# A change to a kernel

A Trainium2 kernel in raw Bass. Each change is traced through the code before it is run; then its result is given, and at the end why.

## The inputs

From the reference program:

~~~python
kernel_name = 'mk_metaformer_d1_conv_nchw256_r4_a75ec5'
_drawn_inputs = setup_inputs
def setup_inputs(seed: int=0):
    np.random.seed(seed)
    _w = jnp.asarray
    def _rec_inputs():
        import jax
        import jax.numpy as jnp
        _gk = jax.random.key(seed)
        x = 7.22e-05 + 1 * jax.random.normal(jax.random.fold_in(_gk, 1), (8, 64, 16, 16), jnp.float32)
        return x
    x = _rec_inputs()
    def _L0_conv_setup():
        import jax, jax.numpy as jnp
        import numpy as np
        key = jax.random.key(seed)
        ks = jax.random.split(key, 7)
        B, C, H, W = (8, 64, 16, 16)
        Ck, Cv, Co = (32, 32, 64)
        s = lambda fan_in: 1.0 / np.sqrt(fan_in)
        return {'x': jax.random.normal(ks[0], (B, C, H, W), dtype=jnp.float32), 'w_kq': jax.random.normal(ks[1], (Ck, C), dtype=jnp.float32) * s(C), 'b_kq': jax.random.normal(ks[2], (Ck,), dtype=jnp.float32) * s(C), 'w_v': jax.random.normal(ks[3], (Cv, C), dtype=jnp.float32) * s(C), 'b_v': jax.random.normal(ks[4], (Cv,), dtype=jnp.float32) * s(C), 'w_o': jax.random.normal(ks[5], (Co, Cv), dtype=jnp.float32) * s(Cv), 'b_o': jax.random.normal(ks[6], (Co,), dtype=jnp.float32) * s(Cv)}
    _L0_conv_all = _L0_conv_setup()
    _L0_conv_in = {k: v for k, v in _L0_conv_all.items() if k in ('w_kq', 'b_kq', 'w_v', 'b_v', 'w_o', 'b_o')}
    del _L0_conv_all
    def _L0_ffn_setup():
        import jax, jax.numpy as jnp
        import numpy as np
        N_EXPERTS = 8
        TOP_K = 2
        key = jax.random.key(seed)
        ks = jax.random.split(key, 5)
        B, T, C, E, H = (8, 512, 64, 8, 682)
        scale = 1.0 / np.sqrt(C)
        return {'x': jax.random.normal(ks[0], (B, T, C), dtype=jnp.float32), 'router_w': jax.random.normal(ks[1], (E, C), dtype=jnp.float32) * scale, 'w1': jax.random.normal(ks[2], (E, H, C), dtype=jnp.float32) * scale, 'w2': jax.random.normal(ks[3], (E, C, H), dtype=jnp.float32) * (1.0 / np.sqrt(H)), 'w3': jax.random.normal(ks[4], (E, H, C), dtype=jnp.float32) * scale}
    _L0_ffn_all = _L0_ffn_setup()
    _L0_ffn_in = {k: v for k, v in _L0_ffn_all.items() if k in ('router_w', 'w1', 'w2', 'w3')}
    del _L0_ffn_all
    return {'x': x, 'L0_conv_w_kq': _L0_conv_in['w_kq'], 'L0_conv_b_kq': _L0_conv_in['b_kq'], 'L0_conv_w_v': _L0_conv_in['w_v'], 'L0_conv_b_v': _L0_conv_in['b_v'], 'L0_conv_w_o': _L0_conv_in['w_o'], 'L0_conv_b_o': _L0_conv_in['b_o'], 'L0_ffn_router_w': _L0_ffn_in['router_w'], 'L0_ffn_w1': _L0_ffn_in['w1'], 'L0_ffn_w2': _L0_ffn_in['w2'], 'L0_ffn_w3': _L0_ffn_in['w3']}
def setup_inputs(seed=0):
    import zlib
    import numpy as np
    out = dict(_drawn_inputs(seed))
    spreads = {}
    factors = {'L0_conv_b_kq': 4.796}
    for name, (base, spread) in spreads.items():
        noise = np.random.default_rng([zlib.crc32(name.encode()), seed]).standard_normal(out[name].shape)
        drawn = base * np.exp(spread * noise) if base else spread * noise
        out[name] = jnp.asarray(drawn.astype(out[name].dtype))
    for name, factor in factors.items():
        out[name] = (out[name] * factor).astype(out[name].dtype)
    return out
~~~

## The kernel

This version passes the check below. Parts that the changes do not touch are left out, as marked.

~~~python
from contextlib import ExitStack
import concourse.bass as bass
from concourse import mybir
F32 = mybir.dt.float32
F32R = mybir.dt.float32r
ALU = mybir.AluOpType
ACT = mybir.ActivationFunctionType
AX = mybir.AxisListType
B, C, N = 8, 64, 256
CK = 32
E, H = 8, 682
P = 128
TILES = B * N // P
BLK = 512
NBLK = B * N // BLK
TPB = BLK // P
BPB = BLK // N
PAIRS = E // 2
CHUNKS = -(-2 * H // P)
SEAM = H // P
SLOTS = SEAM + 1
PW = CHUNKS * P
STEPS = PAIRS * CHUNKS
LAG = 4
# ... lines 25 to 31 stand in the diff
        def sem(name):
            return ctx.enter_context(nc.semaphore(name))
# ... lines 34 to 41 stand in the diff
        w3_raw = sb("w3_raw", [P, 2, PW])
        w2_raw = sb("w2_raw", [P, 2, 2 * SLOTS, C])
# ... lines 44 to 75 stand in the diff
        expo = sb("expo", [P, TILES, E])
        picked = sb("picked", [P, TILES, E])
        gates = sb("gates", [P, TILES, 2, E], F32R)
        gate_stage = sb("gate_stage", [P, TPB, 2 * E])
        gateT = sb("gateT", [2 * E, BLK], F32R)
        act_sb = sb("act_sb", [P, 2, BLK])
        hid = sb("hid", [P, RING, BLK])
        hid_hi = sb("hid_hi", [P, RING, BLK], F32R)
        hid_lo = sb("hid_lo", [P, RING, BLK], F32R)
# ... lines 85 to 90 stand in the diff
        consts_loaded = sem("consts_loaded")
        raw_loaded = [sem("raw_loaded0"), sem("raw_loaded1")]
        stored = sem("stored")
        consts_made = sem("consts_made")
        pool_step = sem("pool_step")
        dve_step = sem("dve_step")
        dve_consts = sem("dve_consts")
# ... lines 98 to 112 stand in the diff
        tn_ready = sem("tn_ready")
        tnT_done = sem("tnT_done")
        hi_ready, lo_ready = sem("t_hi_ready"), sem("t_lo_ready")
        tT_done, tT_copied = sem("tT_done"), sem("tT_copied")
        logits_done, logits_copied = sem("logits_done"), sem("logits_copied")
# ... lines 118 to 127 left out
        gateT_done = sem("gateT_done")
        bank6_read = sem("bank6_read")
        spread_done, spread_copied = sem("spread_done"), sem("spread_copied")
# ... lines 131 to 139 stand in the diff
        def cols(k):
            return slice(BLK * k, BLK * (k + 1))
# ... lines 142 to 158 left out
        def run_blocks(eng, tick):
# ... lines 160 to 164 left out
            for place in range(ROT, STEPS + TAIL):
                tick(NBLK - 1, place, first=False, tail=place >= STEPS)
        block = ctx.enter_context(nc.Block())
        @block.sync
        def _(sp):
# ... lines 170 to 177 stand in the diff
                    sp.dma_start(router_raw[C:P, :], router_t).then_inc(consts_loaded, 16)
            for q in range(PAIRS):
                r = q % 2
                if q >= 2:
                    sp.wait_ge(w_lo_made, 3 * (q - 1))
                for raw, src in ((w1_raw, w1_t), (w3_raw, w3_t)):
                    for half in range(2):
                        sp.dma_start(raw[C * half:C * half + C, r, :], src[:, q, :]).then_inc(raw_loaded[r], 16)
                sp.dma_start(w2_raw[:, r, :, :], w2_t[:, q, :, :]).then_inc(raw_loaded[r], 16)
            with sp.Fori(0, NBLK - 1) as blk:
                sp.wait_ge(bank6_read, blk * 2 + 3)
                sp.dma_start(out[:, bass.ds(blk * BPB, BPB), :],
                             tT[:, bass.ds(blk * BLK, BLK)].rearrange("c (b n) -> c b n", n=N)).then_inc(stored, 16)
            sp.wait_ge(bank6_read, 2 * NBLK)
            sp.dma_start(out[:, BPB * (NBLK - 1):, :],
                         tT[:, cols(NBLK - 1)].rearrange("c (b n) -> c b n", n=N)).then_inc(stored, 16)
            sp.wait_ge(stored, 16 * NBLK)
        @block.gpsimd
# ... lines 196 to 218 stand in the diff
                    nc.gpsimd.tensor_tensor(lo, raw[C:P, r, :], lo.bitcast(F32), ALU.subtract).then_inc(w_lo_made, 1)
                pool.wait_ge(w_hi_made, 3 * q + 3)
                pool.wait_ge(w_lo_made, 3 * q + 2)
# ... lines 222 to 232 stand in the diff
                    return
                n = step_no(base, place)
                pool.wait_ge(hid_hi_made, n + 1)
                if not (first and place < RING):
                    pool.wait_ge(hid_used, n - RING + 1)
                nc.gpsimd.tensor_tensor(hid_lo[:, s % RING, :], hid[:, s % RING, :],
                                        hid_hi[:, s % RING, :].bitcast(F32), ALU.subtract).then_inc(hid_lo_pool, 1)
# ... lines 240 to 255 stand in the diff
                    act.wait_ge(probsT_done, b - 1)
# ... lines 257 to 273 stand in the diff
                nc.scalar.copy(w1_split[:, q, :], w1_raw[:, r, :]).then_inc(w_hi_made, 1)
# ... lines 275 to 295 stand in the diff
                s = place % STEPS
                n = step_no(base, place)
                if not tail:
                    act.wait_ge(h1_done, n + 1)
                    if not (first and place < 2):
                        act.wait_ge(hid_done, n - 1)
                    nc.scalar.activation(act_sb[:, s % 2, :], H1_BANK[s % 2][:], ACT.Silu).then_inc(silu_done, 1)
                if place >= 1 and place <= STEPS or not tail and not (first and place == 0):
# ... lines 304 to 307 left out
                    nc.scalar.copy(hid_hi[:, r, :], hid[:, r, :]).then_inc(hid_hi_made, 1)
                if s in SPREAD_COPY_AT and not tail:
# ... lines 310 to 314 left out
                    nc.scalar.copy(gate_b[:, e % 2, :], bank[7][:]).then_inc(spread_copied, 1)
            run_blocks(act, tick)
        @block.vector
        def _(dve):
            steps = [0]
            def chain(ins):
# ... lines 321 to 420 stand in the diff
            chain(nc.vector.tensor_reduce(top, logits[:], AX.X, ALU.max))
            nc.vector.tensor_tensor(picked[:], logits[:], per_e(top), ALU.subtract).then_inc(shifted, 1)
            other = logits[:].unsqueeze(2).to_broadcast([P, TILES, E, E])
            own = logits[:].unsqueeze(3).to_broadcast([P, TILES, E, E])
            nc.vector.tensor_tensor(cmp_gt, other, own, ALU.is_gt).then_inc(dve_step, 1)
            chain(nc.vector.tensor_tensor(cmp_eq, other, own, ALU.is_equal))
            steps[0] += 1
            dve.wait_ge(dve_step, steps[0])
# ... lines 429 to 435 left out
            nc.vector.tensor_reduce(chosen, picked[:], AX.X, ALU.add).then_inc(dve_step, 1)
# ... lines 437 to 443 left out
            nc.vector.tensor_tensor(gates[:, :, 1, :], picked[:], gates[:, :, 0, :].bitcast(F32),
                                    ALU.subtract).then_inc(gates_ready, 1)
            dve.wait_ge(gates_ready, 1)
            def tick(base, place, first, tail):
# ... lines 448 to 463 left out
                if s == 2 and not tail:
                    dve.wait_ge(gateT_done, base + blk + 1)
                    if not first:
                        dve.wait_ge(spread_done, (base + blk) * E)
                    nc.vector.tensor_copy(gateT[:], bank[6][0:2 * E, :]).then_inc(bank6_read, 1)
# ... lines 469 to 476 left out
                if s in GATE_AT:
                    e, late = GATE_AT[s]
                    of = blk - late
                    if of >= 0 and not (tail and of > 0):
# ... lines 481 to 483 left out
                        if e == 0:
                            if not first:
                                dve.wait_ge(fold_done, base + of)
                            nc.vector.tensor_tensor(acc[:], Y_BANK[e % 2][:], gate_b[:, e % 2, :],
                                                    ALU.mult).then_inc(y_gated, 1)
                        else:
                            nc.vector.tensor_tensor(gated[:], Y_BANK[e % 2][:], gate_b[:, e % 2, :],
                                                    ALU.mult).then_inc(y_gated, 1)
                            dve.wait_ge(y_gated, ee + 1)
                            if e > 1:
                                dve.wait_ge(acc_added, (base + of) * (E - 1) + e - 1)
                            nc.vector.tensor_tensor(acc[:], acc[:], gated[:], ALU.add).then_inc(acc_added, 1)
                if s == RESULT_AT and not first and not (tail and blk == 0):
                    dve.wait_ge(fold_done, base + blk)
                    res = tT[:, bass.ds((base + blk - 1) * BLK, BLK)]
                    nc.vector.tensor_tensor(res, bank[6][0:C, :], res, ALU.add).then_inc(bank6_read, 1)
            run_blocks(dve, tick)
# ... lines 501 to 608 stand in the diff
                q, j = divmod(s, CHUNKS)
                if place < STEPS and j == 0 and (first or base is NBLK - 1 or True):
                    pe.wait_ge(w_hi_made, 3 * (q + 1))
                    pe.wait_ge(w_lo_made, 3 * (q + 1))
                own = bass.ds((base + blk) * BLK, BLK)
                for split, banks, freed, done in ((w1_split, H1_BANK, silu_done, h1_done),
# ... lines 615 to 619 left out
                    nc.tensor.matmul(banks[s % 2][:], w, t_lo[:, own], start=False, stop=True).then_inc(done, 1)
            def down(base, place, first):
# ... lines 622 to 626 left out
                for side, slot in slots:
                    if slot == 0 and not (first and q == 0):
                        pe.wait_ge(y_gated, (base + blk) * E + 2 * q + side - 1)
                    w = w2_split[:, 2 * SLOTS * q + SLOTS * side + slot, :, :]
                    nc.tensor.matmul(Y_BANK[side][:], w, hid_hi[:, s % RING, :], start=(slot == 0), stop=False)
                    ins = nc.tensor.matmul(Y_BANK[side][:], w, hid_lo[:, s % RING, :], start=False,
                                           stop=(slot == SEAM))
                ins.then_inc(hid_used, 1)
            def tick(base, place, first, tail):
# ... lines 636 to 638 left out
                if s == 1 and not tail:
# ... lines 640 to 642 left out
                    for t in range(TPB):
                        ins = nc.tensor.transpose(bank[6][0:2 * E, P * t:P * (t + 1)], gate_stage[:, t, :], ident[:])
                    ins.then_inc(gateT_done, 1)
                if s in SPREAD_AT and not tail:
                    e = SPREAD_AT[s]
                    ee = base * E + blk * E + e
                    if e == 0:
                        pe.wait_ge(bank6_read, 1 if first else (base + blk) * 2)
                    if not (first and e == 0):
                        pe.wait_ge(spread_copied, ee)
                    nc.tensor.matmul(bank[7][:], pick_gate[:, e, :], gateT[:], start=True,
                                     stop=True).then_inc(spread_done, 1)
                if place >= LAG and (not tail or place - LAG < STEPS):
                    down(base, place - LAG, first)
                if s == FOLD_AT and not first and not (tail and blk == 0):
# ... lines 658 to 666 stand in the diff
    from concourse.bass_utils import run_bass_kernel_spmd
    a = {k: np.asarray(v) for k, v in inputs.items()}
    def experts(w):
        w = w.reshape(PAIRS, 2 * H, C).transpose(2, 0, 1)
        return np.concatenate([w, np.zeros((C, PAIRS, PW - 2 * H), w.dtype)], axis=2)
    w2 = np.zeros((PAIRS, 2, SLOTS * P, C), a["L0_ffn_w2"].dtype)
    rows = a["L0_ffn_w2"].transpose(0, 2, 1).reshape(PAIRS, 2, H, C)
    w2[:, 0, 0:H] = rows[:, 0]
    at = H - SEAM * P
# ... lines 676 to 683 stand in the diff
        "w1_t": experts(a["L0_ffn_w1"]),
        "w3_t": experts(a["L0_ffn_w3"]),
        "w2_t": w2.reshape(PAIRS, 2 * SLOTS, P, C).transpose(2, 0, 1, 3),
# ... lines 687 to 694 left out
~~~

## The check

Each version is built for the chip and then run in the instruction-level simulator with its race detector on. The run must end, and the outputs must be finite and agree with the reference within bounds. A version can fail by a data race, a semaphore race, a deadlock, NaN or inf, wrong values, a read of memory that it has not written, or a refusal by the build. The simulator fills memory that was never written with NaN and refuses most reads of bytes that still belong to an earlier tile.

## Change 1, to the kernel above

~~~diff
--- before.py
+++ after.py
@@ -25,7 +25,7 @@
 RING = 4
 ROT = 16
 DVE_LO = [s for s in range(STEPS) if s % 4 == 3]
-def metaformer(nc, x_tok, wk_aug, wv_aug, wo_t, b_o, router_t, w1_t, w3_t, w2_t, out):
+def metaformer(nc, x_tok, wk_t, b_kq, w_v, b_v, wo_t, b_o, router_t, w1_t, w3_t, w2_t, out):
     with ExitStack() as ctx:
         def sb(name, shape, dt=F32):
             return ctx.enter_context(nc.sbuf_tensor(name, shape, dt))
@@ -34,8 +34,8 @@
         bank = [ctx.enter_context(nc.psum_tensor(f"bank{i}", [P, BLK], F32)) for i in range(8)]
         ident = sb("ident", [P, P])
         earlier = sb("earlier", [P, E, E])
-        neg_half = sb("neg_half", [P, TPB])
-        last_row = sb("last_row", [1, C + 1])
+        neg_half = sb("neg_half", [P, TILES])
+        ones_row = sb("ones_row", [1, P])
         pick_gate = sb("pick_gate", [2 * E, E, P], F32R)
         fold = sb("fold", [P, C])
         w1_raw = sb("w1_raw", [P, 2, PW])
@@ -44,32 +44,33 @@
         w1_split = sb("w1_split", [P, PAIRS, PW], F32R)
         w3_split = sb("w3_split", [P, PAIRS, PW], F32R)
         w2_split = sb("w2_split", [P, PAIRS * 2 * SLOTS, 2, C], F32R)
-        wk = sb("wk", [C + 1, CK])
-        wv = sb("wv", [CK, C + 1])
+        wk_raw = sb("wk_raw", [P, CK])
+        wk = sb("wk", [P, CK], F32R)
+        bk = sb("bk", [CK, 1])
+        wv = sb("wv", [CK, 2, C])
+        bv = sb("bv", [CK, 1])
         wo = sb("wo", [CK, C])
         bo = sb("bo", [1, C])
-        wu = sb("wu", [C + 1, C + 1])
+        wu = sb("wu", [P, C], F32R)
         router_raw = sb("router_raw", [P, E])
         router = sb("router", [P, E], F32R)
         x_sb = sb("x_sb", [P, TILES, C])
-        xn = sb("xn", [P, TILES, C])
+        x_bias = sb("x_bias", [P, TILES, C])
         t_sb = sb("t_sb", [P, TILES, C])
         tn = sb("tn", [P, 2, TPB, 2, C])
-        cent = sb("cent", [P, TPB, C])
-        sq = sb("sq", [P, TPB, C])
-        mean = sb("mean", [P, TPB])
-        ssq = sb("ssq", [P, TPB])
+        cent = sb("cent", [P, TILES, C])
+        sq = sb("sq", [P, TILES, C])
+        mean = sb("mean", [P, TILES])
+        ssq = sb("ssq", [P, TILES])
         var = sb("var", [P, 2, TILES])
         rstd = sb("rstd", [P, 2, TILES])
-        xT = sb("xT", [C + 1, 2, BLK])
-        kq = sb("kq", [CK, 2, BLK])
         t_hi = sb("t_hi", [P, NBLK * BLK], F32R)
         t_lo = sb("t_lo", [P, NBLK * BLK], F32R)
         tT = sb("tT", [C, NBLK * BLK])
-        u_sb = sb("u_sb", [P, TILES, C + 1])
+        u_hi = sb("u_hi", [P, TILES, C + 2], F32R)
+        u_lo = sb("u_lo", [P, TILES, C + 2], F32R)
         neg_max = sb("neg_max", [P, B, 2])
-        probs = sb("probs", [P, 2, 2, N])
-        probsT = sb("probsT", [P, 2, 2, N])
+        bias = sb("bias", [P, C])
         inv_sum = sb("inv_sum", [P, B, 2])
         logits = sb("logits", [P, TILES, E])
         small = sb("small", [P, 5, TILES])
@@ -85,6 +86,13 @@
         gate_b = sb("gate_b", [P, 2, BLK])
         gated = sb("gated", [P, BLK])
         acc = sb("acc", [P, BLK])
+        x_hi = t_hi[:].rearrange("p (k n) -> p k n", n=BLK)
+        x_lo = t_lo[:].rearrange("p (k n) -> p k n", n=BLK)
+        probs = act_sb[:].rearrange("p r (i n) -> p r i n", n=N)
+        probsT_hi = hid_hi[:, 0:2, :].rearrange("p r (j n) -> p r j n", n=N)
+        probsT_lo = hid_lo[:, 0:2, :].rearrange("p r (j n) -> p r j n", n=N)
+        kq_hi, kq_lo = hid_hi[0:CK, 2:4, :], hid_lo[0:CK, 2:4, :]
+        xn = hid[:].rearrange("p r (t h c) -> p (r t) h c", h=2, c=C)
         cmp_gt = hid[:, 0:2, :].rearrange("p a (t e f) -> p (a t) e f", e=E, f=E)
         cmp_eq = hid[:, 2:4, :].rearrange("p a (t e f) -> p (a t) e f", e=E, f=E)
         x_loaded = [sem(f"x_loaded{k}") for k in range(NBLK)]
@@ -98,15 +106,16 @@
         var_ready = sem("var_ready")
         rstd_ready = sem("rstd_ready")
         xn_ready = sem("xn_ready")
-        xT_done, xT_copied = sem("xT_done"), sem("xT_copied")
-        kq_done, kq_copied = sem("kq_done"), sem("kq_copied")
-        u_done, u_copied = sem("u_done"), sem("u_copied")
-        wu_done, wu_copied = sem("wu_done"), sem("wu_copied")
+        xT_done, x_hi_ready, x_lo_ready = sem("xT_done"), sem("x_hi_ready"), sem("x_lo_ready")
+        kq_done, kq_hi_ready, kq_lo_ready = sem("kq_done"), sem("kq_hi_ready"), sem("kq_lo_ready")
+        u_done, u_hi_ready, u_lo_ready = sem("u_done"), sem("u_hi_ready"), sem("u_lo_ready")
+        wu_done, bias_done, bias_added = sem("wu_done"), sem("bias_done"), sem("bias_added")
+        bias_copied = sem("bias_copied")
         sim_done = sem("sim_done")
         max_ready = sem("max_ready")
         probs_ready = sem("probs_ready")
         probsT_done = sem("probsT_done")
-        probsT_copied = [sem("probsT_copied_dve"), sem("probsT_copied_act")]
+        probsT_hi_ready, probsT_lo_ready = sem("probsT_hi_ready"), sem("probsT_lo_ready")
         attn_done = sem("attn_done")
         sum_inverted = sem("sum_inverted")
         t_ready = sem("t_ready")
@@ -131,9 +140,10 @@
         y_gated = sem("y_gated")
         acc_added = sem("acc_added")
         fold_done = sem("fold_done")
-        S_BANK, PT_BANK, O_BANK = bank[0:2], bank[2:4], bank[4:6]
+        S_BANK, PT_BANK, O_BANK, U_BANK = bank[0:2], bank[2:4], bank[4], bank[5]
+        T_BANK, K_BANK = bank[6], bank[7]
         H1_BANK, H3_BANK, Y_BANK = bank[0:2], bank[2:4], bank[4:6]
-        CONST_DMAS = 6
+        CONST_DMAS = 10
         RAW_DMAS = 5
         def tiles(k):
             return slice(TPB * k, TPB * (k + 1))
@@ -170,8 +180,12 @@
             for k in range(NBLK):
                 sp.dma_start(x_sb[:, tiles(k), :], x_tok[:, tiles(k), :]).then_inc(x_loaded[k], 16)
                 if k == 0:
-                    sp.dma_start(wk[:], wk_aug).then_inc(consts_loaded, 16)
-                    sp.dma_start(wv[:], wv_aug).then_inc(consts_loaded, 16)
+                    sp.dma_start(wk_raw[0:C, :], wk_t).then_inc(consts_loaded, 16)
+                    sp.dma_start(wk_raw[C:P, :], wk_t).then_inc(consts_loaded, 16)
+                    sp.dma_start(bk[:], b_kq).then_inc(consts_loaded, 16)
+                    sp.dma_start(wv[:, 0, :], w_v).then_inc(consts_loaded, 16)
+                    sp.dma_start(wv[:, 1, :], w_v).then_inc(consts_loaded, 16)
+                    sp.dma_start(bv[:], b_v).then_inc(consts_loaded, 16)
                     sp.dma_start(wo[:], wo_t).then_inc(consts_loaded, 16)
                     sp.dma_start(bo[:], b_o).then_inc(consts_loaded, 16)
                     sp.dma_start(router_raw[0:C, :], router_t).then_inc(consts_loaded, 16)
@@ -196,23 +210,21 @@
         def _(pool):
             nc.gpsimd.memset(ident[:], 0.0).then_inc(pool_step, 1)
             nc.gpsimd.memset(earlier[:], 1.0).then_inc(pool_step, 1)
-            nc.gpsimd.memset(last_row[:], 0.0).then_inc(pool_step, 1)
             nc.gpsimd.memset(neg_half[:], -0.5).then_inc(consts_made, 1)
-            pool.wait_ge(pool_step, 3)
+            pool.wait_ge(pool_step, 2)
             nc.gpsimd.affine_select(out=ident[:], in_=ident[:], compare_op=ALU.not_equal, fill=1.0, base=0,
                                     pattern=[[-1, P]], channel_multiplier=1).then_inc(consts_made, 1)
             nc.gpsimd.affine_select(out=earlier[:], in_=earlier[:], compare_op=ALU.is_gt, fill=0.0, base=0,
                                     pattern=[[1, E], [-1, E]], channel_multiplier=0).then_inc(consts_made, 1)
-            nc.gpsimd.memset(last_row[:, C:C + 1], 1.0).then_inc(consts_made, 1)
-            def inverse_deviation(norm, k):
-                n = norm * TPB + 0
-                pool.wait_ge(var_ready, ORDER.index((norm, k)) + 1)
-                nc.gpsimd.tensor_tensor(rstd[:, norm, tiles(k)], var[:, norm, tiles(k)], neg_half[:, 0:TPB],
+            def inverse_deviation(n, norm, own):
+                pool.wait_ge(var_ready, n + 1)
+                nc.gpsimd.tensor_tensor(rstd[:, norm, own], var[:, norm, own], neg_half[:, own],
                                         ALU.pow).then_inc(rstd_ready, 1)
             def split_low(q):
                 r = q % 2
                 pool.wait_ge(raw_loaded[r], 16 * RAW_DMAS * (q // 2 + 1))
-                pool.wait_ge(rstd_ready, ORDER.index((1, q)) + 1)
+                pool.wait_ge(rstd_ready, 3 + q)
+                pool.wait_ge(bias_added, 1)
                 for i, (raw, split) in enumerate(((w1_raw, w1_split), (w3_raw, w3_split))):
                     pool.wait_ge(w_hi_made, 3 * q + i + 1)
                     lo = split[C:P, q, :]
@@ -222,11 +234,15 @@
                 part = slice(2 * SLOTS * q, 2 * SLOTS * (q + 1))
                 nc.gpsimd.tensor_tensor(w2_split[:, part, 1, :], w2_raw[:, r, :, :],
                                         w2_split[:, part, 0, :].bitcast(F32), ALU.subtract).then_inc(w_lo_made, 1)
-            pool.wait_ge(consts_made, 4)
-            for i, (norm, k) in enumerate(ORDER):
-                inverse_deviation(norm, k)
-                if norm:
-                    split_low(k)
+            pool.wait_ge(consts_made, 3)
+            inverse_deviation(0, 0, tiles(0))
+            inverse_deviation(1, 0, slice(TPB, TILES))
+            pool.wait_ge(bias_copied, 1)
+            nc.gpsimd.tensor_tensor(x_bias[:], x_sb[:], bias[:].unsqueeze(1).to_broadcast([P, TILES, C]),
+                                    ALU.add).then_inc(bias_added, 1)
+            for k in range(NBLK):
+                inverse_deviation(2 + k, 1, tiles(k))
+                split_low(k)
             def tick(base, place, first, tail):
                 s = place % STEPS
                 if s in DVE_LO or tail:
@@ -240,16 +256,19 @@
             run_blocks(pool, tick)
         @block.scalar
         def _(act):
-            def xT_copy(k):
+            def x_high(k):
                 act.wait_ge(xT_done, k + 1)
-                if k >= 2:
-                    act.wait_ge(u_done, k - 1)
-                nc.scalar.copy(xT[0:C, k % 2, :], bank[6][0:C, :]).then_inc(xT_copied, 1)
-            def kq_copy(k):
+                nc.scalar.copy(x_hi[:, k, :], T_BANK[:]).then_inc(x_hi_ready, 1)
+            def kq_high(k):
                 act.wait_ge(kq_done, k + 1)
                 if k >= 2:
                     act.wait_ge(sim_done, BPB * (k - 1))
-                nc.scalar.copy(kq[:, k % 2, :], bank[7][0:CK, :]).then_inc(kq_copied, 1)
+                nc.scalar.activation(kq_hi[:, k % 2, :], K_BANK[0:CK, :], ACT.Identity,
+                                     bias=bk[:]).then_inc(kq_hi_ready, 1)
+            def u_high(k):
+                act.wait_ge(u_done, k + 1)
+                nc.scalar.copy(u_hi[:, tiles(k), 0:C],
+                               U_BANK[:, 0:TPB * C].rearrange("p (t c) -> p t c", c=C)).then_inc(u_hi_ready, 1)
             def exponentials(b):
                 act.wait_ge(max_ready, b + 1)
                 if b >= 2:
@@ -257,17 +276,17 @@
                 for i in range(2):
                     nc.scalar.activation(probs[:, b % 2, i, :], S_BANK[b % 2][:, N * i:N * (i + 1)], ACT.Exp,
                                          bias=neg_max[:, b, i:i + 1]).then_inc(probs_ready, 1)
-            def probsT_copy(b):
+            def probsT_high(b):
                 act.wait_ge(probsT_done, b + 1)
                 if b >= 2:
                     act.wait_ge(attn_done, b - 1)
-                nc.scalar.copy(probsT[:, b % 2, :, :], PT_BANK[b % 2][:]).then_inc(probsT_copied[1], 1)
+                nc.scalar.copy(probsT_hi[:, b % 2, :, :], PT_BANK[b % 2][:]).then_inc(probsT_hi_ready, 1)
             def t_high(k):
                 act.wait_ge(tnT_done, k + 1)
-                nc.scalar.copy(t_hi[:, cols(k)], bank[7][:]).then_inc(hi_ready, 1)
+                nc.scalar.copy(t_hi[:, cols(k)], T_BANK[:]).then_inc(hi_ready, 1)
             def tT_copy(k):
                 act.wait_ge(tT_done, k + 1)
-                nc.scalar.copy(tT[:, cols(k)], bank[6][0:C, :]).then_inc(tT_copied, 1)
+                nc.scalar.copy(tT[:, cols(k)], K_BANK[0:C, :]).then_inc(tT_copied, 1)
             def split_high(q):
                 r = q % 2
                 act.wait_ge(raw_loaded[r], 16 * RAW_DMAS * (q // 2 + 1))
@@ -275,21 +294,26 @@
                 nc.scalar.copy(w3_split[:, q, :], w3_raw[:, r, :]).then_inc(w_hi_made, 1)
                 nc.scalar.copy(w2_split[:, 2 * SLOTS * q:2 * SLOTS * (q + 1), 0, :],
                                w2_raw[:, r, :, :]).then_inc(w_hi_made, 1)
-            xT_copy(0)
-            kq_copy(0)
+            x_high(0)
+            act.wait_ge(consts_loaded, 16 * CONST_DMAS)
+            kq_high(0)
+            u_high(0)
             for k in range(NBLK + 1):
-                if k < NBLK:
-                    exponentials(BPB * k)
-                    exponentials(BPB * k + 1)
-                if k + 1 < NBLK:
-                    xT_copy(k + 1)
-                    kq_copy(k + 1)
+                two = range(BPB * k, BPB * (k + 1)) if k < NBLK else ()
+                for b in two:
+                    exponentials(b)
                 if k >= 1:
                     t_high(k - 1)
                     tT_copy(k - 1)
+                for b in two:
+                    probsT_high(b)
+                if k + 1 < NBLK:
+                    x_high(k + 1)
                 if k < NBLK:
-                    probsT_copy(BPB * k + 1)
                     split_high(k)
+                if k + 1 < NBLK:
+                    kq_high(k + 1)
+                    u_high(k + 1)
             act.wait_ge(shifted, 1)
             nc.scalar.activation(expo[:], picked[:], ACT.Exp).then_inc(exponents, 1)
             def tick(base, place, first, tail):
@@ -321,100 +345,143 @@
                 steps[0] += 1
                 ins.then_inc(dve_step, 1)
                 dve.wait_ge(dve_step, steps[0])
-            def statistics(norm, k, src):
-                chain(nc.vector.tensor_reduce(mean[:], src, AX.X, ALU.add))
-                chain(nc.vector.tensor_scalar(mean[:], mean[:], 1.0 / C, None, ALU.mult))
-                chain(nc.vector.tensor_tensor(cent[:], src, mean[:].unsqueeze(2).to_broadcast([P, TPB, C]),
-                                              ALU.subtract))
-                chain(nc.vector.tensor_tensor(sq[:], cent[:], cent[:], ALU.mult))
-                chain(nc.vector.tensor_reduce(ssq[:], sq[:], AX.X, ALU.add))
-                nc.vector.tensor_scalar(var[:, norm, tiles(k)], ssq[:], 1.0 / C, 1e-5 if norm else 1e-6,
+            def over_channels(v, n):
+                return v.unsqueeze(2).to_broadcast([P, n, C])
+            def statistics(norm, own, src):
+                n = own.stop - own.start
+                chain(nc.vector.tensor_reduce(mean[:, own], src, AX.X, ALU.add))
+                chain(nc.vector.tensor_scalar(mean[:, own], mean[:, own], 1.0 / C, None, ALU.mult))
+                chain(nc.vector.tensor_tensor(cent[:, own, :], src, over_channels(mean[:, own], n), ALU.subtract))
+                chain(nc.vector.tensor_tensor(sq[:, own, :], cent[:, own, :], cent[:, own, :], ALU.mult))
+                chain(nc.vector.tensor_reduce(ssq[:, own], sq[:, own, :], AX.X, ALU.add))
+                nc.vector.tensor_scalar(var[:, norm, own], ssq[:, own], 1.0 / C, 1e-5 if norm else 1e-6,
                                         ALU.mult, ALU.add).then_inc(var_ready, 1)
-            def normalise_x(k):
-                dve.wait_ge(x_loaded[k], 16)
-                statistics(0, k, x_sb[:, tiles(k), :])
-                dve.wait_ge(rstd_ready, ORDER.index((0, k)) + 1)
-                nc.vector.tensor_tensor(xn[:, tiles(k), :], cent[:],
-                                        rstd[:, 0, tiles(k)].unsqueeze(2).to_broadcast([P, TPB, C]),
+            def normalise_x(n, own):
+                dve.wait_ge(rstd_ready, n + 1)
+                both = [P, own.stop - own.start, 2, C]
+                nc.vector.tensor_tensor(xn[:, own, :, :], cent[:, own, :].unsqueeze(2).to_broadcast(both),
+                                        rstd[:, 0, own].unsqueeze(2).unsqueeze(3).to_broadcast(both),
                                         ALU.mult).then_inc(xn_ready, 1)
-                dve.wait_ge(xn_ready, k + 1)
+            def t_statistics(k):
+                dve.wait_ge(t_ready, TPB * (k + 1))
+                if k == 0:
+                    dve.wait_ge(xn_ready, 2)
+                statistics(1, tiles(k), t_sb[:, tiles(k), :])
             def normalise_t(k):
-                dve.wait_ge(t_ready, TPB * (k + 1))
-                statistics(1, k, t_sb[:, tiles(k), :])
-                dve.wait_ge(rstd_ready, ORDER.index((1, k)) + 1)
+                dve.wait_ge(rstd_ready, 3 + k)
                 if k >= 2:
                     dve.wait_ge(tnT_done, k - 1)
-                for half in range(2):
-                    ins = nc.vector.tensor_tensor(tn[:, k % 2, :, half, :], cent[:],
-                                                  rstd[:, 1, tiles(k)].unsqueeze(2).to_broadcast([P, TPB, C]),
-                                                  ALU.mult)
-                    ins.then_inc(tn_ready, 1)
-                dve.wait_ge(tn_ready, 2 * (k + 1))
-            def u_copy(k):
-                dve.wait_ge(u_done, k + 1)
-                nc.vector.tensor_copy(u_sb[:, tiles(k), :],
-                                      bank[6][:, 0:TPB * (C + 1)].rearrange("p (t c) -> p t c", c=C + 1)
-                                      ).then_inc(u_copied, 1)
+                both = [P, TPB, 2, C]
+                nc.vector.tensor_tensor(tn[:, k % 2, :, :, :], cent[:, tiles(k), :].unsqueeze(2).to_broadcast(both),
+                                        rstd[:, 1, tiles(k)].unsqueeze(2).unsqueeze(3).to_broadcast(both),
+                                        ALU.mult).then_inc(tn_ready, 1)
+            def x_low(k):
+                dve.wait_ge(x_hi_ready, k + 1)
+                nc.vector.tensor_tensor(x_lo[:, k, :], T_BANK[:], x_hi[:, k, :].bitcast(F32),
+                                        ALU.subtract).then_inc(x_lo_ready, 1)
+            def kq_low(k):
+                dve.wait_ge(kq_hi_ready, k + 1)
+                if k >= 2:
+                    dve.wait_ge(sim_done, BPB * (k - 1))
+                nc.vector.scalar_tensor_tensor(out=kq_lo[:, k % 2, :], in0=K_BANK[0:CK, :], scalar=bk[:],
+                                               in1=kq_hi[:, k % 2, :].bitcast(F32), op0=ALU.add,
+                                               op1=ALU.subtract).then_inc(kq_lo_ready, 1)
+            def u_low(k):
+                dve.wait_ge(u_hi_ready, k + 1)
+                nc.vector.tensor_tensor(u_lo[:, tiles(k), 0:C],
+                                        U_BANK[:, 0:TPB * C].rearrange("p (t c) -> p t c", c=C),
+                                        u_hi[:, tiles(k), 0:C].bitcast(F32), ALU.subtract).then_inc(u_lo_ready, 1)
             def row_max(b):
                 dve.wait_ge(sim_done, b + 1)
                 nc.vector.tensor_reduce(neg_max[:, b, :], S_BANK[b % 2][:].rearrange("p (i n) -> p i n", n=N),
                                         AX.X, ALU.max, negate=True).then_inc(max_ready, 1)
-            def probsT_copy(b):
-                dve.wait_ge(probsT_done, b + 1)
+            def probsT_low(b):
+                dve.wait_ge(probsT_hi_ready, b + 1)
                 if b >= 2:
                     dve.wait_ge(attn_done, b - 1)
-                nc.vector.tensor_copy(probsT[:, b % 2, :, :], PT_BANK[b % 2][:].rearrange("p (j n) -> p j n", n=N)
-                                      ).then_inc(probsT_copied[0], 1)
+                nc.vector.tensor_tensor(probsT_lo[:, b % 2, :, :], PT_BANK[b % 2][:].rearrange("p (j n) -> p j n", n=N),
+                                        probsT_hi[:, b % 2, :, :].bitcast(F32), ALU.subtract
+                                        ).then_inc(probsT_lo_ready, 1)
             def residual(b):
-                o = O_BANK[b % 2][:, 0:2 * (C + 1)].rearrange("p (i c) -> p i c", c=C + 1)
+                at = (b % BPB) * 2 * (C + 2)
+                o = O_BANK[:, at:at + 2 * (C + 2)].rearrange("p (i c) -> p i c", c=C + 2)
                 dve.wait_ge(attn_done, b + 1)
+                if b == 0:
+                    dve.wait_ge(bias_added, 1)
                 nc.vector.reciprocal(inv_sum[:, b, :], o[:, :, C]).then_inc(sum_inverted, 1)
                 dve.wait_ge(sum_inverted, b + 1)
                 for i in range(2):
                     nc.vector.scalar_tensor_tensor(out=t_sb[:, 2 * b + i, :], in0=o[:, i, 0:C],
-                                                   scalar=inv_sum[:, b, i:i + 1], in1=x_sb[:, 2 * b + i, :],
+                                                   scalar=inv_sum[:, b, i:i + 1], in1=x_bias[:, 2 * b + i, :],
                                                    op0=ALU.mult, op1=ALU.add).then_inc(t_ready, 1)
             def t_low(k):
                 dve.wait_ge(hi_ready, k + 1)
-                nc.vector.tensor_tensor(t_lo[:, cols(k)], bank[7][:], t_hi[:, cols(k)].bitcast(F32),
+                nc.vector.tensor_tensor(t_lo[:, cols(k)], T_BANK[:], t_hi[:, cols(k)].bitcast(F32),
                                         ALU.subtract).then_inc(lo_ready, 1)
             def logits_copy(k):
                 dve.wait_ge(logits_done, k + 1)
                 nc.vector.tensor_copy(logits[:, tiles(k), :],
-                                      bank[6][:, 0:TPB * E].rearrange("p (t e) -> p t e", e=E)
+                                      K_BANK[:, 0:TPB * E].rearrange("p (t e) -> p t e", e=E)
                                       ).then_inc(logits_copied, 1)
-            nc.vector.memset(xT[C:C + 1, :, :], 1.0).then_inc(dve_consts, 1)
-            normalise_x(0)
-            normalise_x(1)
+            nc.vector.memset(ones_row[:], 1.0).then_inc(dve_consts, 1)
+            nc.vector.memset(u_hi[:, :, C:C + 2].bitcast(F32), 0.0).then_inc(dve_step, 1)
+            nc.vector.memset(u_lo[:, :, C:C + 2].bitcast(F32), 0.0).then_inc(dve_step, 1)
+            steps[0] += 2
+            dve.wait_ge(dve_step, steps[0])
+            nc.vector.memset(u_hi[:, :, C:C + 1].bitcast(F32), 1.0).then_inc(dve_consts, 1)
+            first, others = tiles(0), slice(TPB, TILES)
+            dve.wait_ge(x_loaded[0], 16)
+            statistics(0, first, x_sb[:, first, :])
             dve.wait_ge(consts_loaded, 16 * CONST_DMAS)
-            dve.wait_ge(consts_made, 4)
-            chain(nc.vector.tensor_copy(router[:], router_raw[:]))
-            nc.vector.tensor_tensor(router[C:P, :], router_raw[C:P, :], router[C:P, :].bitcast(F32),
+            for whole, split in ((router_raw[:], router), (wk_raw[:], wk)):
+                chain(nc.vector.tensor_copy(split[:], whole))
+                nc.vector.tensor_tensor(split[C:P, :], whole[C:P, :], split[C:P, :].bitcast(F32),
+                                        ALU.subtract).then_inc(dve_consts, 1)
+            normalise_x(0, first)
+            dve.wait_ge(wu_done, 1)
+            chain(nc.vector.tensor_copy(wu[:], bank[0][:, 0:C]))
+            nc.vector.tensor_tensor(wu[C:P, :], bank[0][C:P, 0:C], wu[C:P, :].bitcast(F32),
                                     ALU.subtract).then_inc(dve_consts, 1)
-            nc.vector.tensor_tensor(pick_gate[:], ident[0:2 * E, 0:E].unsqueeze(2).to_broadcast([2 * E, E, P]),
-                                    ident[0:2 * E, E:2 * E].unsqueeze(2).to_broadcast([2 * E, E, P]),
-                                    ALU.add).then_inc(dve_consts, 1)
-            nc.vector.tensor_tensor(fold[:], ident[:, 0:C], ident[:, C:P], ALU.add).then_inc(dve_consts, 1)
-            dve.wait_ge(wu_done, 1)
-            nc.vector.tensor_copy(wu[:, 0:C], bank[5][0:C + 1, 0:C]).then_inc(wu_copied, 1)
-            nc.vector.tensor_copy(wu[:, C:C + 1], ident[0:C + 1, C:C + 1]).then_inc(wu_copied, 1)
-            u_copy(0)
+            dve.wait_ge(bias_done, 1)
+            nc.vector.tensor_copy(bias[:], bank[1][:, 0:C]).then_inc(bias_copied, 1)
+            x_low(0)
+            for k in range(1, NBLK):
+                dve.wait_ge(x_loaded[k], 16)
+            statistics(0, others, x_sb[:, others, :])
+            kq_low(0)
+            u_low(0)
+            row_max(0)
+            normalise_x(1, others)
+            row_max(1)
             for k in range(NBLK + 1):
-                if k < NBLK:
-                    row_max(BPB * k)
-                    row_max(BPB * k + 1)
-                if k + 1 < NBLK:
-                    u_copy(k + 1)
+                two = range(BPB * k, BPB * (k + 1)) if k < NBLK else ()
                 if k >= 1:
                     t_low(k - 1)
+                if k == 0:
+                    dve.wait_ge(consts_made, 3)
+                    nc.vector.tensor_tensor(pick_gate[:], ident[0:2 * E, 0:E].unsqueeze(2).to_broadcast([2 * E, E, P]),
+                                            ident[0:2 * E, E:2 * E].unsqueeze(2).to_broadcast([2 * E, E, P]),
+                                            ALU.add).then_inc(dve_consts, 1)
+                    nc.vector.tensor_tensor(fold[:], ident[:, 0:C], ident[:, C:P], ALU.add).then_inc(dve_consts, 1)
+                for b in two:
+                    probsT_low(b)
+                if k + 1 < NBLK:
+                    x_low(k + 1)
+                if k >= 1:
                     logits_copy(k - 1)
+                for b in two:
+                    residual(b)
+                if k + 1 < NBLK:
+                    kq_low(k + 1)
+                    u_low(k + 1)
                 if k < NBLK:
-                    probsT_copy(BPB * k)
-                    residual(BPB * k)
-                    residual(BPB * k + 1)
-                    if k + 2 < NBLK:
-                        normalise_x(k + 2)
+                    t_statistics(k)
+                if k + 1 < NBLK:
+                    row_max(BPB * (k + 1))
+                if k < NBLK:
                     normalise_t(k)
+                if k + 1 < NBLK:
+                    row_max(BPB * (k + 1) + 1)
             top, total, chosen, share = (small[:, i, :] for i in range(4))
             per_e = lambda v: v.unsqueeze(2).to_broadcast([P, TILES, E])
             dve.wait_ge(logits_copied, NBLK)
@@ -501,108 +568,123 @@
         @block.tensor
         def _(pe):
             def transpose_x(k):
-                pe.wait_ge(xn_ready, k + 1)
-                if k >= 3:
-                    pe.wait_ge(logits_copied, k - 2)
+                pe.wait_ge(xn_ready, min(k, 1) + 1)
                 if k >= 1:
-                    pe.wait_ge(u_copied, k)
+                    pe.wait_ge(x_lo_ready, k)
+                if k >= 2:
+                    pe.wait_ge(lo_ready, k - 1)
                 for t in range(TPB):
-                    ins = nc.tensor.transpose(bank[6][0:C, P * t:P * (t + 1)], xn[:, TPB * k + t, :], ident[:])
+                    ins = nc.tensor.transpose(T_BANK[:, P * t:P * (t + 1)], xn[:, TPB * k + t, :, :], ident[:])
                 ins.then_inc(xT_done, 1)
             def key_query(k):
-                pe.wait_ge(xT_copied, k + 1)
+                pe.wait_ge(x_hi_ready, k + 1)
                 if k >= 1:
-                    pe.wait_ge(kq_copied, k)
-                if k >= 3:
-                    pe.wait_ge(lo_ready, k - 2)
-                nc.tensor.matmul(bank[7][0:CK, :], wk[:], xT[:, k % 2, :], start=True, stop=True).then_inc(kq_done, 1)
+                    pe.wait_ge(kq_lo_ready, k)
+                if k >= 2:
+                    pe.wait_ge(logits_copied, k - 1)
+                nc.tensor.matmul(K_BANK[0:CK, :], wk[:], x_hi[:, k, :], start=True, stop=False)
+                pe.wait_ge(x_lo_ready, k + 1)
+                nc.tensor.matmul(K_BANK[0:CK, :], wk[:], x_lo[:, k, :], start=False,
+                                 stop=True).then_inc(kq_done, 1)
             def value_out(k):
-                if k == 0:
-                    pe.wait_ge(wu_copied, 2)
-                pe.wait_ge(xT_copied, k + 1)
+                if k >= 1:
+                    pe.wait_ge(u_lo_ready, k)
                 for t in range(TPB):
-                    ins = nc.tensor.matmul(bank[6][:, (C + 1) * t:(C + 1) * (t + 1)], xT[:, k % 2, P * t:P * (t + 1)],
-                                           wu[:], start=True, stop=True)
+                    for part, ends in ((x_hi, (True, False)), (x_lo, (False, True))):
+                        ins = nc.tensor.matmul(U_BANK[:, C * t:C * (t + 1)], part[:, k, P * t:P * (t + 1)],
+                                               wu[:], start=ends[0], stop=ends[1])
                 ins.then_inc(u_done, 1)
             def similarity(b):
                 k, i0 = b // BPB, N * (b % BPB)
-                pe.wait_ge(kq_copied, k + 1)
+                pe.wait_ge(kq_hi_ready, k + 1)
+                pe.wait_ge(kq_lo_ready, k + 1)
                 if b >= 2:
                     pe.wait_ge(probs_ready, 2 * (b - 1))
                 for i in range(2):
-                    ins = nc.tensor.matmul(S_BANK[b % 2][:, N * i:N * (i + 1)],
-                                           kq[:, k % 2, i0 + P * i:i0 + P * (i + 1)], kq[:, k % 2, i0:i0 + N],
-                                           start=True, stop=True)
+                    n = 0
+                    for left in (kq_hi, kq_lo):
+                        for right in (kq_hi, kq_lo):
+                            ins = nc.tensor.matmul(S_BANK[b % 2][:, N * i:N * (i + 1)],
+                                                   left[:, k % 2, i0 + P * i:i0 + P * (i + 1)],
+                                                   right[:, k % 2, i0:i0 + N], start=(n == 0), stop=(n == 3))
+                            n += 1
                 ins.then_inc(sim_done, 1)
             def transpose_probs(b):
                 pe.wait_ge(probs_ready, 2 * (b + 1))
                 if b >= 2:
-                    pe.wait_ge(probsT_copied[b % 2], b // 2)
+                    pe.wait_ge(probsT_lo_ready, b - 1)
                 for i in range(2):
                     for j in range(2):
                         ins = nc.tensor.transpose(PT_BANK[b % 2][:, N * j + P * i:N * j + P * (i + 1)],
                                                   probs[:, b % 2, i, P * j:P * (j + 1)], ident[:])
                 ins.then_inc(probsT_done, 1)
             def attend(b):
-                pe.wait_ge(probsT_copied[b % 2], b // 2 + 1)
-                pe.wait_ge(u_copied, b // BPB + 1)
+                at = (b % BPB) * 2 * (C + 2)
+                pe.wait_ge(probsT_lo_ready, b + 1)
+                pe.wait_ge(u_hi_ready, b // BPB + 1)
+                pe.wait_ge(u_lo_ready, b // BPB + 1)
                 if b >= 2:
-                    pe.wait_ge(t_ready, 2 * (b - 1))
+                    pe.wait_ge(t_ready, TPB * (b // BPB))
                 for i in range(2):
+                    n = 0
                     for j in range(2):
-                        ins = nc.tensor.matmul(O_BANK[b % 2][:, (C + 1) * i:(C + 1) * (i + 1)],
-                                               probsT[:, b % 2, j, P * i:P * (i + 1)], u_sb[:, 2 * b + j, :],
-                                               start=(j == 0), stop=(j == 1))
+                        for left in (probsT_hi, probsT_lo):
+                            for right in (u_hi, u_lo):
+                                ins = nc.tensor.matmul(O_BANK[:, at + (C + 2) * i:at + (C + 2) * (i + 1)],
+                                                       left[:, b % 2, j, P * i:P * (i + 1)], right[:, 2 * b + j, :],
+                                                       start=(n == 0), stop=(n == 7))
+                                n += 1
                 ins.then_inc(attn_done, 1)
             def transpose_t(k):
-                pe.wait_ge(tn_ready, 2 * (k + 1))
-                pe.wait_ge(kq_copied, min(k + 3, NBLK))
-                pe.wait_ge(u_copied, min(k + 3, NBLK))
-                if k >= 1:
-                    pe.wait_ge(lo_ready, k)
-                    pe.wait_ge(logits_copied, k)
+                pe.wait_ge(tn_ready, k + 1)
+                pe.wait_ge(x_lo_ready, min(k + 2, NBLK))
                 for t in range(TPB):
-                    ins = nc.tensor.transpose(bank[7][:, P * t:P * (t + 1)],
-                                              tn[:, k % 2, t, :, :], ident[:])
+                    ins = nc.tensor.transpose(T_BANK[:, P * t:P * (t + 1)], tn[:, k % 2, t, :, :], ident[:])
                 ins.then_inc(tnT_done, 1)
+                pe.wait_ge(kq_lo_ready, min(k + 2, NBLK))
                 for t in range(TPB):
-                    ins = nc.tensor.transpose(bank[6][0:C, P * t:P * (t + 1)], t_sb[:, TPB * k + t, :], ident[:])
+                    ins = nc.tensor.transpose(K_BANK[0:C, P * t:P * (t + 1)], t_sb[:, TPB * k + t, :], ident[:])
                 ins.then_inc(tT_done, 1)
             def route(k):
                 pe.wait_ge(tT_copied, k + 1)
-                pe.wait_ge(hi_ready, k + 1)
                 pe.wait_ge(lo_ready, k + 1)
-                pe.wait_ge(dve_consts, 2)
                 for t in range(TPB):
                     own = slice(BLK * k + P * t, BLK * k + P * (t + 1))
                     for part, ends in ((t_hi, (True, False)), (t_lo, (False, True))):
-                        ins = nc.tensor.matmul(bank[6][:, E * t:E * (t + 1)], part[:, own], router[:],
+                        ins = nc.tensor.matmul(K_BANK[:, E * t:E * (t + 1)], part[:, own], router[:],
                                                start=ends[0], stop=ends[1])
                 ins.then_inc(logits_done, 1)
             pe.wait_ge(consts_loaded, 16 * CONST_DMAS)
-            pe.wait_ge(consts_made, 4)
-            nc.tensor.matmul(bank[5][0:C + 1, 0:C], wv[:], wo[:], start=True, stop=False)
-            nc.tensor.matmul(bank[5][0:C + 1, 0:C], last_row[:], bo[:], start=False, stop=True).then_inc(wu_done, 1)
+            pe.wait_ge(consts_made, 3)
+            pe.wait_ge(dve_consts, 2)
+            nc.tensor.matmul(bank[0][:, 0:C], wv[:], wo[:], start=True,
+                             stop=True).then_inc(wu_done, 1)
+            nc.tensor.matmul(bank[1][:, 0:C], bv[:].to_broadcast([CK, P]), wo[:], start=True, stop=False)
+            nc.tensor.matmul(bank[1][:, 0:C], ones_row[:], bo[:], start=False, stop=True).then_inc(bias_done, 1)
             transpose_x(0)
-            pe.wait_ge(dve_consts, 1)
+            pe.wait_ge(dve_consts, 5)
             key_query(0)
             value_out(0)
+            pe.wait_ge(bias_copied, 1)
+            similarity(0)
+            similarity(1)
             for k in range(NBLK + 1):
-                if k < NBLK:
-                    similarity(BPB * k)
-                    similarity(BPB * k + 1)
+                two = range(BPB * k, BPB * (k + 1)) if k < NBLK else ()
+                if k >= 1:
+                    transpose_t(k - 1)
+                for b in two:
+                    transpose_probs(b)
                 if k + 1 < NBLK:
                     transpose_x(k + 1)
+                if k >= 1:
+                    route(k - 1)
+                for b in two:
+                    attend(b)
+                if k + 1 < NBLK:
                     key_query(k + 1)
                     value_out(k + 1)
-                if k >= 1:
-                    transpose_t(k - 1)
-                    route(k - 1)
-                if k < NBLK:
-                    for b in range(BPB * k, BPB * (k + 1)):
-                        transpose_probs(b)
-                    for b in range(BPB * k, BPB * (k + 1)):
-                        attend(b)
+                    similarity(BPB * (k + 1))
+                    similarity(BPB * (k + 1) + 1)
             def up(base, place, first):
                 blk, s = divmod(place, STEPS)
                 n = step_no(base, place)
@@ -658,9 +740,8 @@
                     pe.wait_ge(acc_added, (base + blk) * (E - 1))
                     pe.wait_ge(bank6_read, (base + blk) * 2 - (1 if tail else 0))
                     nc.tensor.matmul(bank[6][0:C, :], fold[:], acc[:], start=True, stop=True).then_inc(fold_done, 1)
-            pe.wait_ge(dve_consts, 4)
+            pe.wait_ge(dve_consts, 7)
             run_blocks(pe, tick)
-ORDER = [(0, 0), (0, 1)] + [p for k in range(NBLK) for p in ([(0, k + 2)] if k + 2 < NBLK else []) + [(1, k)]]
 def kernel(**inputs):
     import numpy as np
     import concourse.bacc as bacc
@@ -676,8 +757,10 @@
     w2[:, 1, at:at + H] = rows[:, 1]
     arrays = {
         "x_tok": a["x"].reshape(B, C, N // P, P).transpose(3, 0, 2, 1).reshape(P, TILES, C),
-        "wk_aug": np.concatenate([a["L0_conv_w_kq"].T, a["L0_conv_b_kq"][None]], axis=0),
-        "wv_aug": np.concatenate([a["L0_conv_w_v"], a["L0_conv_b_v"][:, None]], axis=1),
+        "wk_t": a["L0_conv_w_kq"].T,
+        "b_kq": a["L0_conv_b_kq"][:, None],
+        "w_v": a["L0_conv_w_v"],
+        "b_v": a["L0_conv_b_v"][:, None],
         "wo_t": a["L0_conv_w_o"].T,
         "b_o": a["L0_conv_b_o"][None],
         "router_t": a["L0_ffn_router_w"].T,
~~~

### Trace

**Step 1. The hunks in order.**
- Signature: `wk_t, b_kq, w_v, b_v` replace the augmented weights.
- SBUF: new `ones_row`, `wk_raw`, `bk`, `bv`, `x_bias`, `bias`, `u_hi`, `u_lo`. `cent`, `sq`, `mean`, `ssq` and `neg_half` grow to all tiles. `xT`, `kq`, `last_row`, `u_sb`, and the old `xn`, `probs`, `probsT` go.
- Aliases: `x_hi/x_lo` on `t_hi/t_lo`, `probs` on `act_sb`, `probsT_*` and `kq_*` on `hid_hi/hid_lo`, `xn` on `hid`.
- Semaphores: hi/lo pairs replace the copied ones of `xT`, `kq`, `u` and `probsT`; `bias_*` are new.
- Banks: `O_BANK` becomes the single bank 4; `U_BANK` is 5, `T_BANK` 6, `K_BANK` 7.
- SP: ten constant DMAs.
- Pool: `consts_made` totals 3; `x_bias` is added; `ORDER` goes.
- ACT, DVE, PE: bodies and loop order are rewritten; PE's last constant wait is 7.
- Host: four new arrays.

**Step 2. Space and shapes.** The removed `xT`, `kq`, old `xn`, `probs` and `probsT` free about 20 KiB per partition. `x_bias`, the `u` pair net of `u_sb`, and the wider `cent` and `sq` add about 14 to 15 KiB, so the total shrinks. `xn` views 4 x 512 as 16 tiles x 2 x 64, exactly `hid`. Host `b_kq` is [32,1] and `w_v` is [32,64], matching `bk` and `wv[:, i, :]`.

**Step 3. Constant counts.** SP issues six new DMAs plus `wo`, `bo` and two router halves: 10 = `CONST_DMAS`. `dve_consts` rises at `ones_row` (1), the `u_hi` ones (2), router (3), `wk` (4), `wu` (5), `pick_gate` (6) and `fold` (7). PE waits 2 before `ones_row` is read, 5 before `key_query(0)`, and 7 before the blocks. `consts_made` gets `neg_half`, `ident` and `earlier`; all shown waits ask for 3. These agree.

**Step 4. Is the start-up circular?** DVE does statistics on tiles 0, Pool raises `rstd_ready` to 1, and `normalise_x(0, first)` follows. DVE then waits `wu_done`, which PE issues after needing from DVE only `dve_consts` 2. PE's `transpose_x(0)` needs `xn_ready` 1; ACT `x_high(0)` and DVE `x_low(0)` follow. `key_query(0)` needs `dve_consts` 5, already issued before `x_low(0)`. `kq_low(0)`, `u_low(0)`, `row_max(0)`, `normalise_x(1, others)` and `row_max(1)` each have a producer ahead. No cycle here.

**Step 5. Norm counts.** `var_ready` is 1 and 2 for x, then 3+k for t. Pool's `inverse_deviation(2 + k, ...)` waits 3+k and produces `rstd_ready` 3+k, which `normalise_t(k)` awaits. Pool's `x_bias` reads all of `x_sb` after `var_ready` 2, itself after all four x loads. `cent` tiles 0 are rewritten only after `dve.wait_ge(xn_ready, 2)`. Ordered.

**Step 6. Middle trip, k=1.** PE: `transpose_t(0)` needs `tn_ready` 1, `x_lo_ready` 2, `kq_lo_ready` 2, all from trip 0. ACT: `exp(2)`, `exp(3)`, then `t_high(0)`, `tT_copy(0)`, `probsT_high(2)`, `(3)`. DVE: `t_low(0)`, `probsT_low`, `x_low(2)`, `logits_copy(0)`, residuals. PE's `transpose_x(2)` asks `lo_ready` 1 and `route(0)` asks `tT_copied` 1. Each is produced without needing a later PE instruction. SP's third weight load wants `w_lo_made` 3, from `split_low(0)` after `rstd_ready` 3. No cycle.

**Step 7. Last trips: are banks 6 and 7 reused too early?** At k=4 `transpose_t(3)` writes `T_BANK` after `t_low(2)`; `route(2)` earlier on PE had waited `lo_ready` 3. It writes `K_BANK` after `logits_copy(2)`. No direct `logits_copied` wait exists, but `pe.wait_ge(tn_ready, k + 1)` at 4 follows `normalise_t(3)`, which stands after `logits_copy(2)` on DVE. Covered.

**Step 8. Aliased buffers.** `t_high(k)` overwrites `x_hi[:, k, :]` after `tnT_done` k+1, which PE issues after `key_query(k)` and `value_out(k)`; the Trainium skill's TensorE page says matmuls complete in program order. `probsT_hi` uses ring slots 0 and 1, `kq_hi` slots 2 and 3. `kq_high(2)` waits `sim_done` 2, and `probsT` slots wait `attn_done` b-1. `probs` waits `probsT_done` b-1. `cmp_gt` overwrites `xn` after `logits_copied`, behind every PE read. These hold.

**Step 9. First writes.** `u_hi` columns C and C+1 are memset, then C set to 1 after a `dve_step` wait; `u_lo` gets zeros. `u_high` and `u_low` fill 0:C. PE has passed `dve_consts` 5 before `attend`. Nothing is read unwritten.

**Step 10. Banks read by ACT then DVE.** For T, K, U and PT, the DVE `*_low` waits the ACT `*_hi_ready`, and PE's next write waits `*_lo_ready`. `S_BANK[b % 2]`: `row_max`, then the exponentials through `max_ready`, then `similarity(b+2)` on `probs_ready`. Each bank has one accessor at a time. Banks 0 and 1 also held `wu` and `bias`; `similarity(0)` waits `bias_copied`, after both DVE reads.

**Step 11. Does the single `O_BANK` keep that property?** `attend(b)` writes `at = (b % BPB) * 2 * (C + 2)`: b=0 uses columns 0:132 and b=1 columns 132:264, both in bank 4, all 128 partitions. Before the change, `O_BANK[b % 2]` put them in banks 4 and 5.

PE issues `attend(0)`, which raises `attn_done` to 1, then `attend(1)`. The latter waits `probsT_lo_ready` 2, `u_hi_ready` 1 and `u_lo_ready` 1; `t_ready` is skipped because b < 2.

DVE's `residual(0)` runs `dve.wait_ge(attn_done, b + 1)`, that is 1, and `bias_added` 1. It then reads `o[:, :, C]` and `o[:, i, 0:C]` in bank 4.

**Step 12. Can another wait order them?** DVE reaches `residual(0)` after `probsT_low(1)` and `x_low(1)`. `x_low(1)` hangs on `transpose_x(1)`, which PE issues before `attend(0)`. Nothing makes `residual(0)` wait for `attn_done` 2, and nothing makes `attend(1)` wait for `residual(0)`. `attend(1)` is sixteen matmuls, so with DVE free its reads fall among those writes.

For b=2, `t_ready` 4 orders `attend(2)` after the earlier pair, but `attend(3)` asks the same 4 and leaves `residual(2)` unordered again. The same happens in all four pairs.

**Step 13. Do disjoint columns save it?** The Trainium skill's PSUM page says a TensorE write and a VectorE read of one bank and quadrant at the same time collide even at disjoint columns, and that guarding must be by bank x quadrant. The values themselves are untouched: `attend(1)`'s opening `start` clears only bits, and group b=0 is finished. So this is a bank conflict, not wrong arithmetic.

**Step 14. Others briefly.** In `value_out`, the four groups in bank 5 are sequential and read only after `u_done`. `kq_low` and `residual` each take one PSUM tensor. GpSimd's `x_bias` touches SBUF alone.

**Step 15. Weighing.** Counts, cycles, aliases and first writes close. The one open place is bank 4, where `residual(0)` and `attend(1)` are unordered on every pair. The forecast is a data race by PSUM bank conflict, first met in trip k=0. The remaining doubt is whether the detector judges by bank or by bytes; by bytes the columns are disjoint and the version would pass.

Verdict before the run: it fails with a data race (chance of passing: 35 in 100).

### Result

The version failed with a data race.

~~~text
PsumBankConflict: PSUM bank conflict (core 0): DVE READ(bank4) and the earlier PE WRITE(bank4) both use PSUM bank 4, partitions 0-31, and nothing orders them: the earlier instruction is PE instruction #77 and engine DVE is only synchronized with PE instructions through #61.
Prior Instruction I-2479 :  PE Matmult out=[dt.float32@bank4_set+198:[[512, 128], [1, 66]]] in=[dt.float32r@u_lo_set+198:[[1056, 128], [1, 66]], dt.float32r@hid_lo_set+896:[[2048, 128], [1, 128]]] start_tensor_calc=False stop_tensor_calc=True tile_size=(128, 128) tile_position=(0, 0)  update:S[attn_done]++1
Current Instruction I-1338 : DVE Reciprocal wait:S[bias_added]>=1 out=[dt.float32@inv_sum_set:[[16, 128], [1, 2]]] in=[dt.float32@bank4_set+64:[[512, 128], [66, 2]]]  update:S[sum_inverted]++1
  Fi
~~~

## Trying a fix

Steps 11 and 12 found it: I-1338 is `residual(0)`'s reciprocal, and I-2479, PE #77 at `bank4_set+198`, is `attend(1)`'s last matmul; DVE is synchronized only through #61, sixteen earlier. DVE must wait for the pair's count; `attend`'s `t_ready` wait covers the return. The message's tail is cut.

~~~diff
--- before.py
+++ after.py
@@ -406,5 +406,5 @@
                 at = (b % BPB) * 2 * (C + 2)
                 o = O_BANK[:, at:at + 2 * (C + 2)].rearrange("p (i c) -> p i c", c=C + 2)
-                dve.wait_ge(attn_done, b + 1)
+                dve.wait_ge(attn_done, BPB * (b // BPB + 1))
                 if b == 0:
                     dve.wait_ge(bias_added, 1)
~~~

Both residuals of pair k now wait for `attn_done` 2k + 2, so no write of the pair is left open; both attends of the next pair already ask `t_ready` 4k + 4, after both residuals. DVE has issued both `probsT_low` calls before it waits, so `attend(2k + 1)` needs nothing behind the new wait. No space or count changes. The remaining risk is a second fault that this conflict hid, in aliases or values. Chance of passing: 86 in 100.

The patched version passed the check.

The run confirms that the patched version builds, ends and passes the check; it was not run on a chip. The patch cures the fault: DVE now reads bank 4 only after both attends of a pair. It gives up the overlap of `residual(2k)` with `attend(2k + 1)`, and keeps the single `O_BANK`. Making `attend(b)` wait for `t_ready` 2b would be another place; that was not run.

## Why change 1 failed

The deciding rule is the message's and that of the Trainium skill's PSUM page: two engines must be ordered per bank and quadrant, even where their columns are disjoint. Before the change, `O_BANK[b % 2]` kept the two batches of a pair in banks 4 and 5. By that page an overlap on a chip raises `PSUM_COLLISION`, and colliding reads mostly return wrong data.

The trace in hindsight. The forecast was right, and steps 11 to 13 decided it. Their sixteen matmuls, the `t_ready` count of 4 for both b=2 and b=3, and the four pairs agree with the code when recounted. Step 13's stored values are indeed untouched, but the page adds that a colliding read mostly returns wrong data. The result settles step 15's doubt: the detector judges by bank, since the columns named are disjoint. The message shows pair 0 alone; the same gap in the later pairs follows from the code.

To carry over. When a change packs outputs that had separate PSUM banks into columns of one bank, check that accesses by any two of TensorE, VectorE and ScalarE to the same bank and 32-partition quadrant are ordered, reads included, and not only those to the same columns.
